# A change to a kernel

A Trainium2 kernel in raw Bass. Each change is traced through the code before it is run; then its result is given, and at the end why.

## The inputs

From the reference program:

~~~python
kernel_name = 'mk_conv_attn_hybrid_d2_conv_nchw128_r2_6cfd5d'
~~~

The reference program's inputs, by name, type and shape:

~~~text
x: float32 [2, 64, 32, 32]
L0_conv_Wq: float32 [64, 64]
L0_conv_bq: float32 [64]
L0_conv_Wk: float32 [64, 64]
L0_conv_bk: float32 [64]
L0_conv_Wv: float32 [64, 64]
L0_conv_bv: float32 [64]
L0_conv_Wo: float32 [64, 64]
L0_conv_bo: float32 [64]
L0_conv_gn_w: float32 [64]
L0_conv_gn_b: float32 [64]
L1_attn_v_matrix: float32 [4, 8, 1, 64, 64]
L1_attn_q_matrix: float32 [4, 8, 1, 64, 64]
L1_ffn_router_w: float32 [64, 8]
L1_ffn_router_b: float32 [8]
L1_ffn_expert_w: float32 [8, 64, 64]
L1_ffn_expert_b: float32 [8, 64]
~~~

## The kernel

This version passes the check below. Parts that the changes do not touch are left out, as marked.

~~~python
from contextlib import ExitStack
from concourse import mybir
ALU = mybir.AluOpType
ACT = mybir.ActivationFunctionType
AX_X = mybir.AxisListType.X
AX_XY = mybir.AxisListType.XY
AX_XYZ = mybir.AxisListType.XYZ
F32 = mybir.dt.float32
F32R = mybir.dt.float32r
BF16 = mybir.dt.bfloat16
U32 = mybir.dt.uint32
P = 128
B = 2
C = 64
N = 1024
H = 8
DH = C // H
NH = 512
HALVES = N // NH
TT = N // P
QB = 256
QT = QB // P
PP = H // 2
BLOCKS = [(b, pp, qh) for b in range(B) for pp in range(PP) for qh in range(HALVES)]
UNITS = TT * len(BLOCKS)
HT = NH // P
VW = 32
LAYERS = 4
NHEAD = 8
E = 8
SCALE = float(DH) ** -0.5
EPS = 1e-5
PARTS = 3
HG = 4
MAX_ROW = 96
SPLIT = 2
OPERAND_LOADS = 10
COMBOS = SPLIT * SPLIT
HEAD_AT = 64
TOP_ROW = COMBOS * DH
HALF_ROWS = 64
SCORE_ROWS = TOP_ROW + SPLIT
CHUNKS = (("q", 0), ("k", 0), ("k", 1), ("q", 1))
BY_POOL_CHUNK = 3
WARM_COLS = 256
SMALL_BANK = 3
TOGETHER = 2
RUNS = UNITS // TOGETHER
RUNS_OF = TT // TOGETHER
LEAD = TT + 2
CATCH_UP = (1, 2, 3)
FILL_FROM = 7
FILL = 8
QK1_RUNS = (1, 2)
DIRECT = 2
NORM_LAG = 3
NORM_AFTER = 5
LAST = len(BLOCKS) - 1
ATTN_T_BANKS = (2, 0, 2)
ST_BANKS = (4, 5, 6)
PV_BANK = 7
P_RING = 8
IN_REST = 11
PROJ_BANKS = (1, 3)
CEN_BANKS = (0, 2, 4, 5)
QUARTER = N // P // 4
LN1_ORDER = (2, 3, 0, 1)
PIECES = ((0, 4), (4, 6), (6, 8))
YT_BANKS = (6, 7, 0, 1)
GT_BANKS = (2, 5)
GB_BANKS = (3, 4, 0, 1, 5)
MOE_BANKS = (6, 7)
OUT_PIECES = ((0, NH), (NH, NH + QB), (NH + QB, N))
GB_LAG = 4
MOE = [(c, b, k) for c in range(2) for k in range(E // 2) for b in range(B)]
BY_POOL = [i for i in range(len(MOE)) if i % 3 == 1]
BY_DVE = [i for i in range(len(MOE)) if i not in BY_POOL]
SCALED = 6
def conv_attn_hybrid_kernel(nc, x, wqk, sel, wv, wo, cols, bv_row, vt, q_pairs, router, expw, expb, rb_row, consts, cbf, ones, out):
    with ExitStack() as ctx:
        def sb(name, shape, dt=F32):
            return ctx.enter_context(nc.sbuf_tensor(name, shape, dt))
        def sem(name):
            return ctx.enter_context(nc.semaphore(name))
        parts_dram = nc.dram_tensor("parts_scratch", (B, SPLIT, P, N), F32, kind="Internal").ap()
        max_dram = nc.dram_tensor("max_scratch", (len(BLOCKS), SPLIT * 2 * HT, P), F32, kind="Internal").ap()
        psum = ctx.enter_context(nc.psum_tensor("psum", [P, 8, 512], F32))
        cen2 = psum[:, 2:6, :].rearrange("p a (h n) -> p (a h) n", h=2)
        x_sb = sb("x_sb", [P, N])
        wqk_sb = sb("wqk_sb", [P, B, P])
        wv_sb = sb("wv_sb", [P, P])
        w_rep = sb("w_rep", [P, 2, P])
        eye_rep = sb("eye_rep", [P, 2, P])
        tops = sb("tops", [P, 2])
        rep_cols = sb("rep_cols", [P, 6])
        idle = sb("idle", [P, P], BF16)
        wo_sb = sb("wo_sb", [P, P])
        cols_sb = sb("cols_sb", [P, 4])
        bv_sb = sb("bv_sb", [P, P])
        vt_sb = sb("vt_sb", [P, LAYERS, 2, NHEAD // 2 * C])
        q_pair = sb("q_pair", [P, LAYERS, NHEAD // 2, C])
        rw_sb = sb("rw_sb", [P, B * E])
        expw_sb = sb("expw_sb", [P, E // 2, C])
        expb_sb = sb("expb_sb", [P, P])
        rb_sb = sb("rb_sb", [P, E])
        consts_sb = sb("consts_sb", [P, 6, P])
        eye2_sb = sb("eye2_sb", [P, C])
        ident, centre, neg_avg, avg, diag_mask, ident_n = (consts_sb[:, i, :] for i in range(6))
        weight_sb = sb("weight_sb", [P, E])
        cbf_sb = sb("cbf_sb", [P, 1 + B * E // 2, P], BF16)
        ident_bf = cbf_sb[:, 0, :]
        select = cbf_sb[:, 1:, :]
        early = sb("early", [P, 8 * N])
        part = [early[:, 2 * s * N:2 * (s + 1) * N].rearrange("p (b n) -> p b n", b=B) for s in range(SPLIT)]
        rest = early[:, 4 * N:6 * N].rearrange("p (b n) -> p b n", b=B)
        rep_part = early[:, 6 * N:8 * N].rearrange("p (i n) -> p i n", n=NH)
        rep_q1 = sb("rep_q1", [P, NH])
        warm = sb("warm", [P, 2])
        qop = sb("qop", [P, B * PP, N], F32R)
        kop = sb("kop", [P, B * PP, N], F32R)
        v_aug = sb("v_aug", [P, TT, B, H, VW])
        negmax = sb("negmax", [P, 2, 2 * HT])
        max_part = sb("max_part", [P, 2, SPLIT, 2 * HT])
        max_wide = sb("max_wide", [P, HT, P], F32R)
        ident_r = sb("ident_r", [P, P], F32R)
        max_row = sb("max_row", [SPLIT * 2 * HT, 2, P])
        probs = sb("probs", [P, P_RING, 2, NH])
        o_sb = sb("o_sb", [P, 2, QB])
        o_tok = sb("o_tok", [P, 2, HT * 2, DH + 1])
        rden = sb("rden", [P, 2, HT, 2])
        attn = sb("attn", [P, TT, B, C])
        spare_q = early
        y = spare_q[:, 0:2 * N].rearrange("p (t b u c) -> p t b u c", t=TT, b=B, u=2)
        yt2 = spare_q[:, 2 * N:4 * N].rearrange("p (b n) -> p b n", b=B)
        res = spare_q[:, 4 * N:5 * N]
        scaled = spare_q[:, 5 * N:5 * N + SCALED * NH].rearrange("p (i n) -> p i n", n=NH)
        spare = probs[:].rearrange("p u j n -> p (u j n)").rearrange("p (a n) -> p a n", n=N)
        aff, t1, z_t, t2 = (spare[:, i, :] for i in range(4))
        gate_copy = spare[:, 4, :].rearrange("p (i n) -> p i n", n=NH)
        z, sq = (spare[:, i, :].rearrange("p (t c) -> p t c", c=P) for i in (6, 7))
        attn_t = sb("attn_t", [P, N])
        fill = attn_t[0:SPLIT, :].rearrange("p (v n) -> p v n", v=2)
        bn = sb("bn", [P, N // QB, 6])
        mv = sb("mv", [P, 2])
        neg_mean, mean_b, diff, dev, grstd, gain, shift = (sb(n, [P, 1]) for n in ("neg_mean", "mean_b", "diff", "dev", "grstd", "gain", "shift"))
        ssq = sb("ssq", [P, TT * B])
        rstd = sb("rstd", [P, TT * B])
# ... lines 148 to 153 left out
        u_l = sb("u_l", [P, P])
        tt_l = sb("tt_l", [P, P])
        tt_f = sb("tt_f", [P, P])
        cen_rw = sb("cen_rw", [P, P + B * E])
        lg = sb("lg", [P, TT * B, E])
        lg2 = sb("lg2", [P, TT * B, E])
        m1 = sb("m1", [P, TT * B])
        m2 = sb("m2", [P, TT * B])
        cand = sb("cand", [P, TT * B, E])
        pick = sb("pick", [P, TT * B])
        hot1 = sb("hot1", [P, TT * B, E])
        hot2 = sb("hot2", [P, TT * B, E])
        dlt = sb("dlt", [P, TT * B])
        ed = sb("ed", [P, TT * B])
        gate1 = sb("gate1", [P, TT * B])
        gates = sb("gates", [P, TT * B, E])
        gate_rest = sb("gate_rest", [P, TT * B, E])
        gate_part = sb("gate_part", [P, TT, P], BF16)
        gate_t = sb("gate_t", [P, N], BF16)
        expb_part = sb("expb_part", [P, 3, P], BF16)
        expb_rest = sb("expb_rest", [P, P])
        names = (
            "warm w_rep_zero in_x0 in_x1 in_w in_cols in_eye in_wqk1 in_v in_c in_bv idle_ready eye_rep_ready tops_zero marks_ready w_rep_ready  fill_ready padded in_fill "
            "small_full rep_cols_ready rep_full rep_act rep_dve rep_pool first_row_in ident_r_ready v_out parts0 parts0_in parts1 in_rest v_ready qk_full v_full "
            "slot_full slot_free st_full st_done rden_ready normed last_full last_normed attn_t_full attn_t_copied pv_done o_copied out_written pool_chain max_split max_out "
            "dve_chain proj_full crw_full crw_ready mean_ready mean_full dev_ready var_full "
            "aff_ready affine_done t1_ready cen1_full sq1_ready z_ready gram0_full zt_full zt_ready gv_full gv_act gv_dve "
            "m_full w_ready u_full u_ready tt_full tt_ready gram_full gram_ready attn2_full t2_ready cen2_full sq2_ready "
            "y_ready yt_full yt_ready logits_read delta_ready exp2_ready gate_zeroed gate_split gt_full "
            "gt0_ready var_ready root_ready rstd_ready gt1_ready gb_full gb_copied scaled_dve scaled_pool moe_done out_done expb_split").split()
        S = {n: sem(n) for n in names}
        ops_in = [sem(f"ops_in{slot}") for slot in range(B * PP)]
        mrow_in = [sem(f"mrow_in{i}") for i in range(2)]
        parts_out = [sem(f"parts_out{b}") for b in range(B)]
        def max_jobs(g):
            start = LEAD + TOGETHER * (g + sum(e < g for e in CATCH_UP))
            return [v for v in range(start, start + TOGETHER * (1 + (g in CATCH_UP))) if v < UNITS]
        def max_of(v):
            blk, k = divmod(v, TT)
            return blk, k // 2, 1 - k % 2
        def scores_of(g):
            a, b = TOGETHER * g, TOGETHER * g + 1
            return [(a, 0), (b, 0), (a, 1), (b, 1)] if max_jobs(g) else [(a, 0), (a, 1), (b, 0), (b, 1)]
        def block_of_rows(g):
            blk = (g + 3) // RUNS_OF
            return blk if (g + 3) % RUNS_OF == 0 and DIRECT <= blk <= LAST else None
        def block_of_output(g):
            blk = (g - 1) // RUNS_OF - 1
            return blk if (g - 1) % RUNS_OF == 0 and 0 <= blk < LAST else None
        ST_JOBS = [("max_r", 0, 0)]
# ... lines 204 to 214 left out
        def st_bank(q):
            return ST_BANKS[q % len(ST_BANKS)]
        block = ctx.enter_context(nc.Block())
        @block.sync
        def _(sp):
            sp.dma_start(x_sb[:, 0:NH], x[:, 0:NH]).then_inc(S["in_x0"], 16)
            sp.dma_start(wqk_sb[:, 0, :], wqk[:, 0, :]).then_inc(S["in_w"], 16)
            sp.dma_start(consts_sb[:, 0, :], consts[:, 0:P]).then_inc(S["in_eye"], 16)
            sp.dma_start(cols_sb[:], cols).then_inc(S["in_cols"], 16)
            sp.dma_start(x_sb[:, NH:], x[:, NH:]).then_inc(S["in_x1"], 16)
            sp.dma_start(wv_sb[:], wv).then_inc(S["in_v"], 16)
            sp.dma_start(bv_sb[:], bv_row).then_inc(S["in_bv"], 16)
            sp.dma_start(wqk_sb[:, 1, :], wqk[:, 1, :]).then_inc(S["in_wqk1"], 16)
            def ones_rows(b):
                sp.wait_ge(S["fill_ready"], 1)
                sp.wait_ge(S["padded"], 2 * (b + 1))
                slots = slice(1, PP) if b == 0 else slice(PP, B * PP)
                for i in range(2):
                    at = HEAD_AT * i + TOP_ROW
                    sp.dma_start(kop[at:at + SPLIT, slots, :].rearrange("p a (c n) -> p (a c) n", n=NH).bitcast(F32),
                                 fill[:, 0:1, :].broadcast_to([SPLIT, HALVES * (slots.stop - slots.start), NH])
                                 ).then_inc(S["in_fill"], 16)
            def store_parts(b):
                sp.wait_ge(S[f"parts{b}"], HALVES)
                for s in range(SPLIT):
                    sp.dma_start(parts_dram[b, s, :, :], part[s][:, b, :]).then_inc(parts_out[b], 16)
            def operands(slot):
                b, pp = divmod(slot, PP)
                sp.wait_ge(parts_out[b], 16 * SPLIT)
                rows = parts_dram[b].rearrange("s (d v) n -> (s d) v n", d=DH)
                for i in range(2):
                    q, k = 2 * pp + i, H + 2 * pp + i
                    for op, v, at, first, size in ((qop, q, 0, 0, 2 * DH), (kop, k, 0, 0, 2 * DH),
                                                   (qop, q, 2 * DH, 0, 2 * DH), (kop, k, 2 * DH, DH, DH),
                                                   (kop, k, 3 * DH, 0, DH)):
                        to = HEAD_AT * i + at
                        sp.dma_start(op[to:to + size, slot, :].bitcast(F32),
                                     rows[first:first + size, v, :]).then_inc(ops_in[slot], 16)
            def max_rows(i):
                b, pp, qh = BLOCKS[i]
                sp.wait_ge(S["st_done"], st_index["max_t", i, 0] + 1)
                sp.dma_start(max_dram[i], max_row[:, i % 2, :]).then_inc(S["max_out"], 16)
                sp.wait_ge(S["max_out"], 16 * (i - DIRECT + 1))
                rows = max_dram[i].rearrange("(s i t) n -> i s (t n)", s=SPLIT, i=2)
                for h in range(2):
                    at = HEAD_AT * h + TOP_ROW
                    sp.dma_start(qop[at:at + SPLIT, b * PP + pp, qh * NH:(qh + 1) * NH].bitcast(F32),
                                 rows[h]).then_inc(mrow_in[i % 2], 16)
            ones_rows(0)
            store_parts(0)
            operands(1)
            operands(2)
            max_rows(2)
            operands(3)
            store_parts(1)
            max_rows(3)
            ones_rows(1)
            sp.dma_start(consts_sb[:, 1:, :], consts[:, P:6 * P].rearrange("p (a n) -> p a n", n=P)).then_inc(S["in_rest"], 16)
            sp.dma_start(cbf_sb[:], cbf.rearrange("p (a n) -> p a n", n=P)).then_inc(S["in_c"], 16)
            max_rows(4)
            operands(4)
            max_rows(5)
            operands(5)
            max_rows(6)
            operands(6)
            max_rows(7)
            operands(7)
            for at, source in ((weight_sb[:], consts[:, 6 * P:6 * P + E]), (cen_rw[:, 0:P], consts[:, P:2 * P]),
                               (rw_sb[:], router), (wo_sb[:], wo), (expw_sb[:], expw), (expb_sb[:], expb),
                               (rb_sb[:], rb_row),
                               (eye2_sb[:], consts[:, 6 * P + E:])):
                sp.dma_start(at, source).then_inc(S["in_rest"], 16)
            max_rows(8)
            sp.dma_start(vt_sb[:], vt).then_inc(S["in_rest"], 16)
            max_rows(9)
            sp.dma_start(q_pair[:], q_pairs).then_inc(S["in_rest"], 16)
            for i in range(10, len(BLOCKS)):
                max_rows(i)
            for n, (first, end) in enumerate(OUT_PIECES):
                sp.wait_ge(S["out_done"], n + 1)
                sp.dma_start(out[:, first:end], res[:, first:end]).then_inc(S["out_written"], 16)
            sp.wait_ge(S["out_written"], 16 * len(OUT_PIECES))
        @block.tensor
        def _(pe):
# ... lines 299 to 302 left out
            def rep_constants():
                pe.wait_ge(S["eye_rep_ready"], 1)
                pe.wait_ge(S["in_cols"], 16)
                for w in range(2):
                    last = nc.tensor.matmul(psum[:, SMALL_BANK, w:w + 1], eye_rep[:, w, :], cols_sb[:, 0:1],
                                            start=True, stop=True, skip_group_check=True)
                last.then_inc(S["small_full"], 1)
            pe.wait_ge(S["w_rep_ready"], 1)
            for i, (what, hf) in enumerate(CHUNKS):
# ... lines 312 to 314 left out
                if i == 0:
                    rep_constants()
            def queries_and_keys(b, hf, bank):
                return nc.tensor.matmul(psum[:, bank, :], wqk_sb[:, b, :], x_sb[:, hf * NH:(hf + 1) * NH],
                                        start=True, stop=True)
            def v_tiles(first):
                c = first // 4
                for t in range(first, first + 2):
                    last = nc.tensor.matmul(psum[:, 6 + c, (t % 4) * P:(t % 4 + 1) * P], x_sb[:, t * P:(t + 1) * P],
                                            wv_sb[:], start=True, stop=True, skip_group_check=True)
                if first % 4 == 2:
                    last.then_inc(S["v_full"], 1)
            def max_half(v, c):
                blk, t, h = max_of(v)
                b, pp, qh = BLOCKS[blk]
                at = slice(HEAD_AT * h, HEAD_AT * h + HALF_ROWS)
                if c == 0:
                    if v >= 2:
                        pe.wait_ge(S["slot_free"], v - 1)
                    if v == 0:
                        pe.wait_ge(S["rep_cols_ready"], 2)
# ... lines 336 to 338 left out
                    if v % (HALVES * TT) == 0 and blk:
                        pe.wait_ge(S["in_fill"], 32 * (b + 1))
                        pe.wait_ge(ops_in[b * PP + pp], 16 * OPERAND_LOADS)
                elif v == 0:
                    pe.wait_ge(S["rep_dve"], 3)
                last = nc.tensor.matmul(psum[:, 2 * (v % 2) + c, :],
                                        qop[at, b * PP + pp, qh * NH + t * P:qh * NH + (t + 1) * P],
                                        kop[at, b * PP + pp, c * NH:(c + 1) * NH], start=True, stop=True)
                if c == HALVES - 1:
                    last.then_inc(S["slot_full"], 1)
            def st_free(job):
                q = st_index[job]
                if q >= len(ST_BANKS):
                    pe.wait_ge(S["st_done"], q - len(ST_BANKS) + 1)
                return st_bank(q)
            def scores(u, h):
                blk, mt = divmod(u, TT)
                b, pp, qh = BLOCKS[blk]
                if mt == 0:
                    if blk < DIRECT and h == 0:
                        pe.wait_ge(S["first_row_in"], blk + 1)
                    elif blk < DIRECT:
                        pe.wait_ge(S["st_done"], st_index["max_r", blk, 0] + 1)
                    else:
                        pe.wait_ge(mrow_in[blk % 2], 32 * ((blk - DIRECT) // 2 + 1))
                if u == 0 and h == 0:
                    pe.wait_ge(S["v_out"], 1)
                bank = st_free(("scores", u, h))
                at = slice(HEAD_AT * h, HEAD_AT * h + HALF_ROWS)
                nc.tensor.matmul(psum[:, bank, :], kop[at, b * PP + pp, mt * P:(mt + 1) * P],
                                 qop[at, b * PP + pp, qh * NH:(qh + 1) * NH],
                                 start=True, stop=True).then_inc(S["st_full"], 1)
            def rows_of_max(blk):
                pe.wait_ge(S["max_split"], blk + 1)
                bank = st_free(("max_r", blk, 0))
                for t in range(HT):
                    last = nc.tensor.matmul(psum[:, bank, t * P:(t + 1) * P], max_wide[:, t, :], ident_r[:],
                                            start=True, stop=True, skip_group_check=True)
                last.then_inc(S["st_full"], 1)
            def fill():
                for _ in range(FILL):
                    nc.tensor.matmul(psum[:, ST_BANKS[1], 0:P], idle[:, 0:P], idle[:],
                                     start=True, stop=True, skip_group_check=True)
            def maxima_to_rows(blk):
                pe.wait_ge(S["max_split"], blk + 1)
                bank = st_free(("max_t", blk, 0))
                nc.tensor.transpose(psum[0:SPLIT * 2 * HT, bank, 0:P], max_part[:, blk % 2, :, :],
                                    ident).then_inc(S["st_full"], 1)
            def output_to_tokens(blk, bank):
                pe.wait_ge(S["o_copied"], blk + 1)
                for q in range(QT):
                    last = nc.tensor.transpose(psum[:, bank, q * P:(q + 1) * P],
                                               o_sb[:, blk % 2, q * P:(q + 1) * P], ident)
                return last
            def attn_to_channels(i):
                if i == 0:
                    pe.wait_ge(S["slot_free"], UNITS)
                    pe.wait_ge(S["normed"], LAST)
                else:
                    pe.wait_ge(S["last_normed"], 1)
                    pe.wait_ge(S["attn_t_copied"], i - 1)
                for q, tile in enumerate(range(*PIECES[i])):
                    last = nc.tensor.transpose(psum[:, ATTN_T_BANKS[i], q * P:(q + 1) * P], attn[:, tile, :, :], ident)
                last.then_inc(S["attn_t_full"], 1)
            def values(u):
                blk, mt = divmod(u, TT)
                b, pp, qh = BLOCKS[blk]
                pe.wait_ge(S["st_done"], max(st_index["scores", u, h] for h in range(2)) + 1)
                if mt == 0 and blk:
                    pe.wait_ge(S["o_copied"], blk)
                if u == 0:
                    pe.wait_ge(S["v_ready"], 1)
                for y in range(2):
                    for h in range(2):
                        j = 2 * y + h
                        last = nc.tensor.matmul(psum[j * VW:(j + 1) * VW, PV_BANK, 0:QB].rearrange("p (x n) -> p x n", x=2),
                                                v_aug[:, mt, b, 2 * pp + h, :],
                                                probs[:, u % P_RING, h, :].rearrange("p (x y n) -> p x y n", x=2, y=2)[:, :, y, :],
                                                start=mt == 0, stop=mt == TT - 1, skip_group_check=True)
                last.then_inc(S["pv_done"], 1)
            def keep_warm(n, bank):
                for _ in range(n):
                    nc.tensor.matmul(psum[:, bank, 0:WARM_COLS], ident_bf, cbf_sb[:, 1:1 + WARM_COLS // P, :],
                                     start=True, stop=True, skip_group_check=True)
            def project(i):
                first, end = PIECES[i]
                pe.wait_ge(S["attn_t_copied"], i + 1)
                if i == 0:
                    pe.wait_ge(S["in_rest"], 16 * IN_REST)
                    pe.wait_ge(S["in_c"], 16)
                nc.tensor.matmul(psum[:, PROJ_BANKS[first // 4], first % 4 * P:(first % 4 + end - first) * P], wo_sb[:],
                                 attn_t[:, first * P:end * P], start=True, stop=True,
                                 skip_group_check=True).then_inc(S["proj_full"], 1)
            for v in range(LEAD):
# ... lines 433 to 436 left out
                elif 3 <= v < FILL_FROM:
# ... lines 438 to 440 left out
                    elif v == 5:
                        pe.wait_ge(S["rep_act"], len(CHUNKS) + 1)
                    v_tiles(2 * (v - 3))
                for c in range(HALVES):
# ... lines 445 to 450 left out
            for g in range(RUNS):
# ... lines 452 to 477 left out
                if g in QK1_RUNS:
                    hf = QK1_RUNS.index(g)
                    pe.wait_ge(S["in_wqk1"], 16)
                    queries_and_keys(1, hf, st_free(("qk", hf, 0))).then_inc(S["st_full"], 1)
                if g == RUNS_OF - 1:
                    rows_of_max(1)
                if block_of_output(g) is not None:
                    blk = block_of_output(g)
                    output_to_tokens(blk, st_free(("out_t", blk, 0))).then_inc(S["st_full"], 1)
                if g:
                    for u in range(TOGETHER * (g - 1) + bool(jobs), TOGETHER * g):
# ... lines 489 to 492 left out
            project(0)
            output_to_tokens(LAST, ATTN_T_BANKS[1]).then_inc(S["last_full"], 1)
            attn_to_channels(1)
            attn_to_channels(2)
# ... lines 497 to 581 left out
            def gates_over_rows(i):
# ... lines 583 to 590 left out
                elif r >= 0:
                    pe.wait_ge(S["gb_copied"], BY_POOL.index(r) + 1)
                nc.tensor.matmul(psum[:, GB_BANKS[i % len(GB_BANKS)], :], select[:, b * (E // 2) + k, :],
                                 gate_t[:, c * NH:(c + 1) * NH], start=True, stop=True).then_inc(S["gb_full"], 1)
            def expert_bias(c):
                for s in range(3):
                    nc.tensor.matmul(psum[:, MOE_BANKS[c], :], expb_part[:, s, :],
                                     gate_t[:, c * NH:(c + 1) * NH], start=s == 0, stop=False,
                                     skip_group_check=True)
            def experts(first):
                pair = range(first, first + B)
                for r in pair:
                    if r in BY_DVE:
                        pe.wait_ge(S["scaled_dve"], BY_DVE.index(r) + 1)
                    else:
                        pe.wait_ge(S["scaled_pool"], BY_POOL.index(r) + 1)
                for r in pair:
                    c, b, k = MOE[r]
                    nc.tensor.matmul(psum[b * C:(b + 1) * C, MOE_BANKS[c], :], expw_sb[:, k, :],
                                     scaled[:, r % SCALED, :], start=False, stop=k == E // 2 - 1,
                                     skip_group_check=True).then_inc(S["moe_done"], 1)
            for i in range(0, len(MOE) + GB_LAG, B):
                if i < len(MOE):
                    for n in range(B):
                        gates_over_rows(i + n)
                r = i - GB_LAG
                if r in (0, len(MOE) // 2):
                    expert_bias(MOE[r][0])
                if r >= 0:
                    experts(r)
        @block.gpsimd
        def _(pool):
            nc.gpsimd.memset(eye_rep[:], 0.0).then_inc(S["pool_chain"], 1)
            nc.gpsimd.memset(v_aug[:], 0.0).then_inc(S["pool_chain"], 1)
            pool.wait_ge(S["pool_chain"], 2)
            pool.wait_ge(S["in_eye"], 16)
            for w in range(2):
                for i in range(2):
                    nc.gpsimd.tensor_copy(
                        eye_rep[:, w, HEAD_AT * i:HEAD_AT * i + TOP_ROW].rearrange("p (r d) -> p r d", d=DH),
                        ident.rearrange("p (o d v) -> p o d v", o=1, d=DH)[:, :, :, w * H + i]
                        .broadcast_to([P, COMBOS, DH])).then_inc(S["pool_chain"], 1)
            pool.wait_ge(S["pool_chain"], 6)
            nc.gpsimd.memset(v_aug[:, :, :, :, DH:DH + 1], 1.0).then_inc(S["eye_rep_ready"], 1)
            pool.wait_ge(S["eye_rep_ready"], 1)
            nc.gpsimd.tensor_copy(ident_r[:], ident).then_inc(S["ident_r_ready"], 1)
            nc.gpsimd.memset(max_wide[:].bitcast(U32), 0).then_inc(S["ident_r_ready"], 1)
            pool.wait_ge(S["ident_r_ready"], 2)
            def pad(b):
                slots = slice(1, PP) if b == 0 else slice(PP, B * PP)
                for n, op in enumerate((qop, kop)):
                    nc.gpsimd.memset(op[:, slots, :].bitcast(U32), 0).then_inc(S["padded"], 1)
                    pool.wait_ge(S["padded"], 2 * b + n + 1)
            pad(0)
            for hf in range(HALVES):
                at = slice(hf * NH, (hf + 1) * NH)
                pool.wait_ge(S["parts0_in"], 2 * (hf + 1))
                nc.gpsimd.tensor_tensor(part[1][:, 0, at].bitcast(F32R), rest[:, 0, at], part[0][:, 0, at],
                                        ALU.subtract).then_inc(S["parts0"], 1)
            pool.wait_ge(S["rep_act"], len(CHUNKS) + 1)
            nc.gpsimd.tensor_tensor(qop[:, 0, NH:], rep_q1[:], rep_part[:, BY_POOL_CHUNK, :], ALU.add).then_inc(S["rep_pool"], 1)
            pool.wait_ge(S["v_out"], 2)
            pool.wait_ge(S["in_bv"], 16)
            v_at = v_aug[:, :, :, :, 0:DH].rearrange("p t b h d -> p t (b h) d")
            nc.gpsimd.tensor_tensor(v_at, v_at,
                                    bv_sb[:].rearrange("p (o h d) -> p o h d", o=1, d=DH).broadcast_to([P, TT, B * H, DH]),
                                    ALU.add).then_inc(S["v_ready"], 1)
            pool.wait_ge(S["v_ready"], 1)
            chain = [6]
            def link(ins):
                chain[0] += 1
                ins.then_inc(S["pool_chain"], 1)
                pool.wait_ge(S["pool_chain"], chain[0])
            split_done = {}
            def split(first, parts, rest_, last_inc):
                link(nc.gpsimd.tensor_copy(parts[0], first))
                link(nc.gpsimd.tensor_tensor(rest_, first, parts[0], ALU.subtract))
                link(nc.gpsimd.tensor_copy(parts[1], rest_))
                nc.gpsimd.tensor_tensor(parts[2], rest_, parts[1], ALU.subtract).then_inc(S[last_inc], 1)
                split_done[last_inc] = split_done.get(last_inc, 0) + 1
                pool.wait_ge(S[last_inc], split_done[last_inc])
            def normalize(blk):
                b, pp, qh = BLOCKS[blk]
                pool.wait_ge(S["rden_ready"], blk + 1)
                dst = attn[:, qh * HT:(qh + 1) * HT, b, pp * 2 * DH:(pp + 1) * 2 * DH]
                nc.gpsimd.tensor_tensor(dst.rearrange("p t (h d) -> p t h d", h=2),
                                        o_tok[:, blk % 2, :, 0:DH].rearrange("p (t h) d -> p t h d", h=2),
                                        rden[:, blk % 2, :, :].rearrange("p t (h o) -> p t h o", o=1)
                                        .broadcast_to([P, HT, 2, DH]), ALU.mult).then_inc(S["normed"], 1)
            for blk in range(len(BLOCKS)):
                if blk >= NORM_LAG:
                    normalize(blk - NORM_LAG)
                pool.wait_ge(S["slot_free"], TT * (blk + 1))
                i = blk % 2
                if blk < DIRECT:
                    if blk:
                        pool.wait_ge(S["st_full"], st_index["max_r", blk - 1, 0] + 1)
                    value = negmax[:, i, :].rearrange("p (h t o) -> p h t o", h=2, o=1)
                    wide = max_wide[:].rearrange("p t (h a) -> p h t a", h=2)
                    top = wide[:, :, :, TOP_ROW:TOP_ROW + 1]
                    link(nc.gpsimd.tensor_copy(top, value))
                    nc.gpsimd.tensor_tensor(wide[:, :, :, TOP_ROW + 1:TOP_ROW + 2], value, top.bitcast(F32),
                                            ALU.subtract).then_inc(S["max_split"], 1)
                else:
                    if blk >= DIRECT + 2:
                        pool.wait_ge(S["st_full"], st_index["max_t", blk - 2, 0] + 1)
                    link(nc.gpsimd.tensor_copy(max_part[:, i, 0, :].bitcast(F32R), negmax[:, i, :]))
                    nc.gpsimd.tensor_tensor(max_part[:, i, 1, :].bitcast(F32R), negmax[:, i, :], max_part[:, i, 0, :],
                                            ALU.subtract).then_inc(S["max_split"], 1)
                pool.wait_ge(S["max_split"], blk + 1)
                if blk == DIRECT:
                    nc.gpsimd.memset(gate_part[:].bitcast(U32), 0).then_inc(S["gate_zeroed"], 1)
                    pool.wait_ge(S["gate_zeroed"], 1)
                for hf in range(HALVES if blk == 1 else 0):
                    at = slice(hf * NH, (hf + 1) * NH)
                    pool.wait_ge(S["st_done"], st_index["qk", hf, 0] + 1)
                    link(nc.gpsimd.tensor_copy(part[0][:, 1, at].bitcast(F32R), rest[:, 1, at]))
                    nc.gpsimd.tensor_tensor(part[1][:, 1, at].bitcast(F32R), rest[:, 1, at], part[0][:, 1, at],
                                            ALU.subtract).then_inc(S["parts1"], 1)
                    pool.wait_ge(S["parts1"], hf + 1)
                    if hf == HALVES - 1:
                        pad(1)
                if blk == 11:
                    pool.wait_ge(S["in_rest"], 16 * IN_REST)
                    split(expb_sb[:], [expb_part[:, s, :] for s in range(3)], expb_rest[:], "expb_split")
            for blk in range(len(BLOCKS) - NORM_LAG, LAST):
                normalize(blk)
            for n, i in enumerate(BY_POOL):
                c, b, k = MOE[i]
                pool.wait_ge(S["gb_copied"], n + 1)
                if i >= SCALED:
                    pool.wait_ge(S["moe_done"], i - SCALED + 1)
                if n == 0:
                    pool.wait_ge(S["yt_ready"], 4)
                nc.gpsimd.tensor_tensor(scaled[:, i % SCALED, :], gate_copy[:, n % 2, :],
                                        yt2[:, b, c * NH:(c + 1) * NH], ALU.mult).then_inc(S["scaled_pool"], 1)
                pool.wait_ge(S["scaled_pool"], n + 1)
        @block.scalar
        def _(act):
# ... lines 730 to 753 left out
            def copy_output(blk):
                act.wait_ge(S["pv_done"], TT * (blk + 1))
                if blk >= 2:
                    act.wait_ge(S["st_full"], st_index["out_t", blk - 2, 0] + 1)
                nc.scalar.activation(o_sb[:, blk % 2, :], psum[:, PV_BANK, 0:QB], ACT.Copy).then_inc(S["o_copied"], 1)
            for q, (kind, n, h) in enumerate(ST_JOBS):
                act.wait_ge(S["st_full"], q + 1)
                bank = st_bank(q)
                if kind == "scores":
                    if n >= P_RING:
                        act.wait_ge(S["pv_done"], n - P_RING + 1)
                    last = nc.scalar.activation(probs[:, n % P_RING, h, :], psum[:, bank, :], ACT.Exp, scale=SCALE)
                elif kind == "max_r":
                    b, pp, qh = BLOCKS[n]
                    for i in range(2):
                        at = HEAD_AT * i + TOP_ROW
                        last = nc.scalar.activation(qop[at:at + SPLIT, b * PP + pp, qh * NH:(qh + 1) * NH],
                                                    psum[at:at + SPLIT, bank, :], ACT.Copy)
                        if i == 0:
                            last.then_inc(S["first_row_in"], 1)
                elif kind == "max_t":
                    if n >= DIRECT + 2:
                        act.wait_ge(mrow_in[n % 2], 32 * ((n - DIRECT) // 2))
                    last = nc.scalar.activation(max_row[:, n % 2, :], psum[0:SPLIT * 2 * HT, bank, 0:P], ACT.Copy)
                elif kind == "qk":
                    last = nc.scalar.activation(rest[:, 1, n * NH:(n + 1) * NH], psum[:, bank, :], ACT.Identity,
                                                bias=cols_sb[:, 0:1])
                else:
                    if n >= 2:
                        act.wait_ge(S["normed"], n - 1)
                    last = nc.scalar.activation(o_tok[:, n % 2, :, :],
                                                psum[:, bank, 0:QT * P].rearrange("p (a v) -> p a v", v=VW)[:, :, 0:DH + 1],
                                                ACT.Copy)
                last.then_inc(S["st_done"], 1)
                if kind == "scores" and (n, h) == (TOGETHER * (n // TOGETHER) + 1, 1):
                    g = n // TOGETHER
                    if g >= RUNS_OF and g % RUNS_OF == 0:
# ... lines 791 to 795 left out
            def roots(i, n):
                act.wait_ge(S["var_ready"], i + 1)
                nc.scalar.activation(root[:, 0:n], var_eps[:, 0:n], ACT.Sqrt).then_inc(S["root_ready"], 1)
# ... lines 799 to 849 left out
        def _(dve):
            V = nc.vector
            chain = [0]
            def link(ins):
                chain[0] += 1
                ins.then_inc(S["dve_chain"], 1)
                dve.wait_ge(S["dve_chain"], chain[0])
# ... lines 857 to 890 left out
            def denominators(blk):
                dve.wait_ge(S["st_done"], st_index["out_t", blk, 0] + 1)
                if blk >= 2:
                    dve.wait_ge(S["normed"], blk - 1)
                V.reciprocal(rden[:, blk % 2, :, :].rearrange("p t h -> p (t h)"),
                             o_tok[:, blk % 2, :, DH]).then_inc(S["rden_ready"], 1)
            for v in range(UNITS):
                blk, t, h = max_of(v)
                i, bank = blk % 2, 2 * (v % 2)
                if v % TT == 0 and blk >= 2:
                    dve.wait_ge(S["max_split"], blk - 1)
                dve.wait_ge(S["slot_full"], v + 1)
                V.tensor_reduce(negmax[:, i, h * HT + t:h * HT + t + 1],
                                psum[:, bank:bank + 2, :].rearrange("p a n -> p (a n)"), AX_X, ALU.max,
                                negate=True).then_inc(S["slot_free"], 1)
                if v % TT == NORM_AFTER and blk >= NORM_LAG:
                    denominators(blk - NORM_LAG)
            for blk in range(len(BLOCKS) - NORM_LAG, LAST):
                denominators(blk)
            def project_statistics(i):
                first, end = PIECES[i]
                dve.wait_ge(S["attn_t_full"], i + 1)
                V.tensor_copy(attn_t[:, first * P:end * P],
                              psum[:, ATTN_T_BANKS[i], 0:(end - first) * P]).then_inc(S["attn_t_copied"], 1)
                dve.wait_ge(S["proj_full"], i + 1)
                for n in range(first // QT, end // QT):
                    at = n * QB % NH
                    last = V.bn_stats(bn[:, n, :], psum[:, PROJ_BANKS[n * QB // NH], at:at + QB])
                link(last)
            project_statistics(0)
            dve.wait_ge(S["last_full"], 1)
            b, pp, qh = BLOCKS[LAST]
            o = psum[:, ATTN_T_BANKS[1], 0:QT * P].rearrange("p (t h v) -> p t h v", t=HT, h=2)
            dve.wait_ge(S["normed"], LAST)
            link(V.reciprocal(rden[:, LAST % 2, :, :], o[:, :, :, DH]))
            V.tensor_tensor(attn[:, qh * HT:(qh + 1) * HT, b, pp * 2 * DH:(pp + 1) * 2 * DH]
                            .rearrange("p t (h d) -> p t h d", h=2), o[:, :, :, 0:DH],
                            rden[:, LAST % 2, :, :].rearrange("p t (h o) -> p t h o", o=1).broadcast_to([P, HT, 2, DH]),
                            ALU.mult).then_inc(S["last_normed"], 1)
            project_statistics(1)
            project_statistics(2)
# ... lines 932 to 939 left out
            def reciprocal_root(i, variance, scale, out, n):
                v, y0, w = var_eps[:, 0:n], root[:, 0:n], newton[:, 0:n]
                V.tensor_scalar(v, variance, scale, EPS, ALU.mult, ALU.add).then_inc(S["var_ready"], 1)
                dve.wait_ge(S["var_ready"], i + 1)
                dve.wait_ge(S["root_ready"], i + 1)
                link(V.reciprocal(y0, y0))
                link(V.tensor_tensor(w, y0, y0, ALU.mult))
                link(V.scalar_tensor_tensor(out=w, in0=w, scalar=-0.5, in1=v, op0=ALU.mult, op1=ALU.mult))
                return V.scalar_tensor_tensor(out=out, in0=w, scalar=1.5, in1=y0, op0=ALU.add, op1=ALU.mult)
# ... lines 949 to 954 left out
            def quarter(i):
                return slice(i * QB, (i + 1) * QB)
# ... lines 957 to 966 left out
            def token_rstd(norm):
                for n, i in enumerate(LN1_ORDER if norm == 1 else range(4)):
                    dve.wait_ge(S[f"sq{norm}_ready"], n + 1)
                    last = V.tensor_reduce(ssq[:, 4 * i:4 * i + 4],
                                           sq[:, QUARTER * i:QUARTER * (i + 1), :].rearrange("p t (b c) -> p (t b) c", b=B),
                                           AX_X, ALU.add)
                link(last)
                return reciprocal_root(norm, ssq[:], 1.0 / C, rstd[:], TT * B)
# ... lines 975 to 1003 left out
            def halves(step):
                for c in range(2):
                    dve.wait_ge(S["dve_chain"], chain[0] - 1)
                    chain[0] += 1
                    step(c).then_inc(S["dve_chain"], 1)
            def of(v, c):
                return v[:, c * G8:(c + 1) * G8]
            def over_e(v, c):
                return of(v, c).rearrange("p (a o) -> p a o", o=1).broadcast_to([P, G8, E])
            def over_tokens(v):
                return v[:].rearrange("p (o e) -> p o e", o=1).broadcast_to([P, G8, E])
# ... lines 1015 to 1021 left out
            def one_hot_of_largest(logits, largest, hot):
                halves(lambda c: V.tensor_reduce(of(largest, c), of(logits, c), AX_X, ALU.max))
                halves(lambda c: V.tensor_tensor(of(cand, c), of(logits, c), over_e(largest, c), ALU.is_equal))
                halves(lambda c: V.tensor_tensor(of(cand, c), of(cand, c), over_tokens(weight_sb), ALU.mult))
                halves(lambda c: V.tensor_reduce(of(pick, c), of(cand, c), AX_X, ALU.max))
                halves(lambda c: V.tensor_tensor(of(hot, c), over_tokens(weight_sb), over_e(pick, c), ALU.is_equal))
# ... lines 1028 to 1030 left out
            one_hot_of_largest(lg2, m2, hot2)
            V.tensor_tensor(dlt[:], m2[:], m1[:], ALU.subtract).then_inc(S["delta_ready"], 1)
            dve.wait_ge(S["exp2_ready"], 1)
            link(V.tensor_scalar(gate1[:], ed[:], 1.0, None, ALU.add))
# ... lines 1035 to 1039 left out
            def by_tile(v, c):
                return of(v, c).rearrange("p (t b) e -> p t (b e)", b=B)
            def gp(s, c):
                return gate_part[:, c * TT // 2:(c + 1) * TT // 2, s * B * E:(s + 1) * B * E]
# ... lines 1044 to 1046 left out
            for c in range(2):
                dve.wait_ge(S["dve_chain"], chain[0] - 1 + c)
                V.tensor_tensor(gp(2, c), by_tile(gate_rest, c), gp(1, c), ALU.subtract).then_inc(S["gate_split"], 1)
            dve.wait_ge(S["gt_full"], 1)
            V.tensor_copy(gate_t[:, 0:NH], psum[:, GT_BANKS[0], 0:NH // 2].bitcast(BF16)).then_inc(S["gt0_ready"], 1)
            for n, i in enumerate(BY_DVE):
# ... lines 1053 to 1059 left out
                if i == BY_DVE[-3]:
                    dve.wait_ge(S["moe_done"], len(MOE) // 2)
                    V.tensor_tensor(res[:, 0:NH], psum[:, MOE_BANKS[0], :], t2[:, 0:NH], ALU.add).then_inc(S["out_done"], 1)
            dve.wait_ge(S["moe_done"], len(MOE))
            for first, end in OUT_PIECES[1:]:
                V.tensor_tensor(res[:, first:end], psum[:, MOE_BANKS[1], first - NH:end - NH], t2[:, first:end],
                                ALU.add).then_inc(S["out_done"], 1)
def kernel(**inputs):
# ... lines 1068 to 1072 left out
    def diag(a, n=B):
        out = np.zeros((n * a.shape[0], n * a.shape[1]), a.dtype)
        for i in range(n):
            out[i * a.shape[0]:(i + 1) * a.shape[0], i * a.shape[1]:(i + 1) * a.shape[1]] = a
        return out
    x = get["x"].reshape(P, N)
    def by_channel(q, k):
        return np.stack([q, k]).reshape(2, H, DH, -1).transpose(2, 0, 1, 3).reshape(P, -1)
# ... lines 1081 to 1084 left out
    cols = np.stack([by_channel(get["bq"], get["bk"])[:, 0]] + [np.tile(get[n], B) for n in ("bo", "gn_w", "gn_b")], 1)
    bv_row = np.broadcast_to(np.tile(get["bv"], B), (P, P))
    v, q = get["attn_v_matrix"][:, :, 0], get["attn_q_matrix"][:, :, 0]
    by_parity = v.reshape(LAYERS, NHEAD // 2, 2, C, C)
    vt = np.tile(by_parity.transpose(4, 0, 2, 1, 3).reshape(C, LAYERS, 2, NHEAD // 2 * C), (B, 1, 1, 1))
# ... lines 1090 to 1093 left out
    expb[:3 * B * E] = np.tile(diag(get["ffn_expert_b"]), (3, 1))
# ... lines 1095 to 1099 left out
    consts = np.concatenate([eye, centre, -avg, avg, diag(np.ones((C, C), f32)), eye * (N * NHEAD),
                             np.broadcast_to(np.arange(E, 0, -1, dtype=f32), (P, E)), np.tile(np.eye(C, dtype=f32), (B, 1))], 1)
# ... lines 1102 to 1119 left out
    for name, a in dict(x=x, wqk=wqk, sel=take.astype(bf), wv=diag(get["Wv"].T.copy()), wo=diag(get["Wo"].T.copy()), cols=cols, bv_row=bv_row, vt=vt,
# ... lines 1121 to 1124 left out
        args.append(nc.dram_tensor(f"in_{name}", a.shape, mybir.dt.from_np(a.dtype), kind="ExternalInput").ap())
    args.append(nc.dram_tensor("out", (P, N), F32, kind="ExternalOutput").ap())
# ... lines 1127 to 1130 left out
~~~

## The check

Each version is built for the chip and then run in the instruction-level simulator with its race detector on. The run must end, and the outputs must be finite and agree with the reference within bounds. A version can fail by a data race, a semaphore race, a deadlock, NaN or inf, wrong values, a read of memory that it has not written, or a refusal by the build. The simulator fills memory that was never written with NaN and refuses most reads of bytes that still belong to an earlier tile. The race detector takes semaphore waits and drains, with what follows from them, as order. Queue order serves between TensorE's matmuls and transposes, except in the row-tile case below; on another engine it does not order a compute instruction's write after an earlier compute instruction's read, whatever the distance. It also counts as data races, when nothing orders them, two engines on one PSUM bank and 32-partition quadrant, reads included; two matmuls from different row tiles of one tiling mode into one bank and quadrant; and two Pool instructions in which different Q7 cores both read or both write the same 16 partitions, the cores being counted from each operand's start partition. A wait on an engine's compute instruction covers its earlier compute instructions. Most reads of SBUF or PSUM bytes last written under another tensor's name are refused, padding included.

## Change 1, to the kernel above

~~~diff
--- before.py
+++ after.py
@@ -83,7 +83,6 @@
         def sem(name):
             return ctx.enter_context(nc.semaphore(name))
         parts_dram = nc.dram_tensor("parts_scratch", (B, SPLIT, P, N), F32, kind="Internal").ap()
-        max_dram = nc.dram_tensor("max_scratch", (len(BLOCKS), SPLIT * 2 * HT, P), F32, kind="Internal").ap()
         psum = ctx.enter_context(nc.psum_tensor("psum", [P, 8, 512], F32))
         cen2 = psum[:, 2:6, :].rearrange("p a (h n) -> p (a h) n", h=2)
         x_sb = sb("x_sb", [P, N])
@@ -120,7 +119,7 @@
         kop = sb("kop", [P, B * PP, N], F32R)
         v_aug = sb("v_aug", [P, TT, B, H, VW])
         negmax = sb("negmax", [P, 2, 2 * HT])
-        max_part = sb("max_part", [P, 2, SPLIT, 2 * HT])
+        max_part = sb("max_part", [P, 2, 2, SPLIT, HT])
         max_wide = sb("max_wide", [P, HT, P], F32R)
         ident_r = sb("ident_r", [P, P], F32R)
         max_row = sb("max_row", [SPLIT * 2 * HT, 2, P])
@@ -175,7 +174,7 @@
         names = (
             "warm w_rep_zero in_x0 in_x1 in_w in_cols in_eye in_wqk1 in_v in_c in_bv idle_ready eye_rep_ready tops_zero marks_ready w_rep_ready  fill_ready padded in_fill "
             "small_full rep_cols_ready rep_full rep_act rep_dve rep_pool first_row_in ident_r_ready v_out parts0 parts0_in parts1 in_rest v_ready qk_full v_full "
-            "slot_full slot_free st_full st_done rden_ready normed last_full last_normed attn_t_full attn_t_copied pv_done o_copied out_written pool_chain max_split max_out "
+            "slot_full slot_free st_full st_done rden_ready normed last_full last_normed attn_t_full attn_t_copied pv_done o_copied out_written pool_chain max_split "
             "dve_chain proj_full crw_full crw_ready mean_ready mean_full dev_ready var_full "
             "aff_ready affine_done t1_ready cen1_full sq1_ready z_ready gram0_full zt_full zt_ready gv_full gv_act gv_dve "
             "m_full w_ready u_full u_ready tt_full tt_ready gram_full gram_ready attn2_full t2_ready cen2_full sq2_ready "
@@ -253,13 +252,10 @@
             def max_rows(i):
                 b, pp, qh = BLOCKS[i]
                 sp.wait_ge(S["st_done"], st_index["max_t", i, 0] + 1)
-                sp.dma_start(max_dram[i], max_row[:, i % 2, :]).then_inc(S["max_out"], 16)
-                sp.wait_ge(S["max_out"], 16 * (i - DIRECT + 1))
-                rows = max_dram[i].rearrange("(s i t) n -> i s (t n)", s=SPLIT, i=2)
                 for h in range(2):
                     at = HEAD_AT * h + TOP_ROW
                     sp.dma_start(qop[at:at + SPLIT, b * PP + pp, qh * NH:(qh + 1) * NH].bitcast(F32),
-                                 rows[h]).then_inc(mrow_in[i % 2], 16)
+                                 max_row[h * SPLIT * HT:(h + 1) * SPLIT * HT, i % 2, :]).then_inc(mrow_in[i % 2], 16)
             ones_rows(0)
             store_parts(0)
             operands(1)
@@ -382,7 +378,7 @@
             def maxima_to_rows(blk):
                 pe.wait_ge(S["max_split"], blk + 1)
                 bank = st_free(("max_t", blk, 0))
-                nc.tensor.transpose(psum[0:SPLIT * 2 * HT, bank, 0:P], max_part[:, blk % 2, :, :],
+                nc.tensor.transpose(psum[0:SPLIT * 2 * HT, bank, 0:P], max_part[:, blk % 2, :, :, :].rearrange("p h s t -> p (h s t)"),
                                     ident).then_inc(S["st_full"], 1)
             def output_to_tokens(blk, bank):
                 pe.wait_ge(S["o_copied"], blk + 1)
@@ -694,9 +690,10 @@
                 else:
                     if blk >= DIRECT + 2:
                         pool.wait_ge(S["st_full"], st_index["max_t", blk - 2, 0] + 1)
-                    link(nc.gpsimd.tensor_copy(max_part[:, i, 0, :].bitcast(F32R), negmax[:, i, :]))
-                    nc.gpsimd.tensor_tensor(max_part[:, i, 1, :].bitcast(F32R), negmax[:, i, :], max_part[:, i, 0, :],
-                                            ALU.subtract).then_inc(S["max_split"], 1)
+                    value = negmax[:, i, :].rearrange("p (h t) -> p h t", h=2)
+                    top, low = (max_part[:, i, :, k, :] for k in range(SPLIT))
+                    link(nc.gpsimd.tensor_copy(top.bitcast(F32R), value))
+                    nc.gpsimd.tensor_tensor(low.bitcast(F32R), value, top, ALU.subtract).then_inc(S["max_split"], 1)
                 pool.wait_ge(S["max_split"], blk + 1)
                 if blk == DIRECT:
                     nc.gpsimd.memset(gate_part[:].bitcast(U32), 0).then_inc(S["gate_zeroed"], 1)
~~~

### Trace

1. The diff, hunk by hunk.
 - `max_dram`, a DRAM scratch of (16, 16, 128), goes.
 - `max_part` becomes [P, 2, 2, SPLIT, HT], indexed (parity, head, split part, t). It stays at 32 fp32 per partition.
 - Semaphore `max_out` leaves `names`.
 - In `max_rows`, the store, its wait and the `rows` view go. Each of the two loads now takes `max_row[h * 8:(h + 1) * 8, i % 2, :]` and still increments `mrow_in[i % 2]`.
 - `maxima_to_rows` transposes `max_part` through a `p (h s t)` view.
 - The Pool split writes `top` and `low`, strided views of `max_part`.

2. Pool operands. `negmax[:, i, h * HT + t]` is written by the DVE reduce, so `value = ...rearrange("p (h t) -> p h t", h=2)` has shape [128, 2, 4] with steps 4 and 1. `max_part[:, i, :, k, :]` has shape [128, 2, 4] with head step 8, t step 1 and offset 16i + 4k. For i=0, k=0 it covers elements 0-3 and 8-11; for k=1, elements 4-7 and 12-15. The two interleave without overlap and fill all 16. Bitcasting fp32 to F32R keeps 4 bytes, so the strides stand. All operands are SBUF with partitions from dim 0, as Pool requires.

3. Pool ordering. Does the subtract read `top` too soon? The copy is wrapped in `link`, which increments `pool_chain` and waits for it. The second instruction follows that completion and increments `max_split`, followed by `pool.wait_ge(S["max_split"], blk + 1)`. The number of `link` calls in the maximum split of a block is still one, and each raises `chain[0]` and the semaphore together, so the two keep in step. Closed. Reuse of a parity: at blk=4, `st_full` must reach the index of `("max_t", 2, 0)` plus 1, so the transpose that read parity 0 is complete. At blk=15 it is `max_t` 13. These guards are unchanged, and the new views stay inside the parity.

4. Transpose. `max_part[:, blk % 2, :, :, :]` has dims h step 8, s step 4, t step 1, contiguous, so `p (h s t)` is [128, 16] with unit step. Input partitions number 128, `ident` is [128, 128], and the output `psum[0:16, bank, 0:P]` is 16 by 128 fp32, 512 bytes in one bank. Output row = 8h + 4s + t. Both Pool halves are complete before it: `pe.wait_ge(S["max_split"], blk + 1)` is met by the second instruction, which came after the wait on the first. All 16 columns are written, so no unwritten element enters.

5. ACT copy. `max_row[:, n % 2, :]` receives rows 0..15 from PSUM in the same order, then `st_done` rises. `sp.wait_ge(S["st_done"], st_index["max_t", i, 0] + 1)` still precedes the DMAs, so the copy is visible to them.

6. DMA values. For h=0 the source is partitions 0-7, for h=1 partitions 8-15, each 128 floats at parity i % 2. The destination is `qop[at:at + 2, slot, qh * 512:(qh + 1) * 512]` with at = 32 or 96. Both sides hold 1024 elements. In source order element (4s + t, n) is number 512s + 128t + n; in destination order that number is row s, column 128t + n. Formerly `rows[h]` was `s (t n)` of rows numbered s, i, t, which gives the same mapping. First block i=2: BLOCKS[2] = (0, 1, 0), slot 1, columns 0-511. Middle i=9: (1, 0, 1), slot 4, columns 512-1023. Last i=15: (1, 3, 1), slot 7, columns 512-1023. Values agree.

7. DMA legality. Source shape [8, 128] meets destination [2, 512]; would the build refuse it? Each side is a plain pattern with dim 0 on partitions and a contiguous second dim, so neither steps partitions in a later dim, which the Trainium skill (DMA: Bandwidth & Descriptors) warns against. That page picks the engine count from the sizes of both sides' slowest dims separately, largest k dividing both: here 8 and 2 give k = 2. Each engine then has four source rows and one destination row, 512 elements each. Descriptor counts are tiny. No dtype cast: both are F32 after `bitcast`. SP issues it and SBUF to SBUF is within a DMA's reach. No printed copy shows the builder comparing shapes or only counts, and the Trainium skill does not say, so some doubt stays here.

8. Does ACT overwrite `max_row` while the new DMAs read it? Formerly `max_out` proved the store read; now the loads are the readers. For n=4, `act.wait_ge(mrow_in[0], 32 * 1)`: both loads of block 2 give 16 each, so 32 means both complete. For n=5, `mrow_in[1]` at 32 covers block 3. For n=9, 32 * 3 = 96 covers blocks 3, 5 and 7. For n=15, 32 * 6 = 192 covers blocks 3, 5, 7, 9, 11 and 13. Blocks 2 and 3 write fresh halves. The line closes the hazard in full.

9. Can increments of a later block fill an earlier wait on `mrow_in`? Two loads share it, but waits ask for the full 32 of the pair. Block 4's loads need `st_done` of `max_t` 4, and that ACT copy waits for 32 on `mrow_in[0]` first. So block 4 cannot increment before block 2 is complete. The PE wait `32 * ((blk - DIRECT) // 2 + 1)` is 32 for blk=2 and 224 for blk=15, the seven pairs 3..15. No mixed count.

10. Does the removed `max_out` wait protect `qop`? The max matmuls read rows 32 and 33 of each head half over the block's columns, and need the zeros there. The DMA follows `st_done` of `max_t`, behind `max_split` i+1, behind `slot_free` at TT * (i + 1), which covers every max matmul of block i. The other qh uses other columns. The zero fill is ordered too: `ones_rows(0)` waits `padded` 2 before `max_rows(2)`, and `ones_rows(1)` waits 4 before `max_rows(8)`. `operands` writes rows 0-31 and 64-95, apart from 32-33 and 96-97. PE reads the new rows only after `mrow_in`.

11. Deadlock and leftovers. SP loses one wait per block and gains none, so no cycle is added. No printed line names `max_out` or `max_dram` after the edit; left-out lines cannot be judged. SP no longer pauses between the loads and later `operands`, but those have their own `parts_out` waits and disjoint destinations.

12. Weighing. Layout, transpose order, counts and reuse all agree. The riskiest new access is the direct DMA read of `max_row`, closed against reuse by `act.wait_ge(mrow_in[n % 2], 32 * ((n - DIRECT) // 2))`. The residual risk is a build refusal of an [8, 128] to [2, 512] copy; nothing printed supports one. The forecast is a pass.

Verdict before the run: it passes the check (chance of passing: 84 in 100).

### Result

The version passed the check.

## Why change 1 passed

A near version was refused by the build:

~~~text
AssertionError: Cannot rearrange SBTensorHandle or PSumTensorHandle across different partitions
  line 1126, in kernel: conv_attn_hybrid_kernel(nc, *args)
  line 217, in conv_attn_hybrid_kernel: @block.sync
  line 265, in _: max_rows(2)
  line 260, in max_rows: .rearrange("(s t) n -> s t n", s=SPLIT)).then_inc(mrow_in[i % 2], 16)
~~~

From that version to this one:

~~~diff
--- before.py
+++ after.py
@@ -255,8 +255,6 @@
                 for h in range(2):
                     at = HEAD_AT * h + TOP_ROW
-                    sp.dma_start(qop[at:at + SPLIT, b * PP + pp, qh * NH:(qh + 1) * NH].bitcast(F32)
-                                 .rearrange("s (t n) -> s t n", n=P),
-                                 max_row[h * SPLIT * HT:(h + 1) * SPLIT * HT, i % 2, :]
-                                 .rearrange("(s t) n -> s t n", s=SPLIT)).then_inc(mrow_in[i % 2], 16)
+                    sp.dma_start(qop[at:at + SPLIT, b * PP + pp, qh * NH:(qh + 1) * NH].bitcast(F32),
+                                 max_row[h * SPLIT * HT:(h + 1) * SPLIT * HT, i % 2, :]).then_inc(mrow_in[i % 2], 16)
             ones_rows(0)
             store_parts(0)
~~~

`max_rows` now reads eight partitions of `max_row` straight into two partitions of `qop`. Each side stays a plain pattern: source `max_row[h * SPLIT * HT:(h + 1) * SPLIT * HT, i % 2, :]` is [8, 128], destination [2, 512], both 1024 floats. Nothing reshapes the partition dimension, and the build takes the differing shapes.

The near version spelled out the match with `.rearrange("(s t) n -> s t n", s=SPLIT)` on `max_row`. That splits eight partitions into two dimensions, and the builder stopped there: "Cannot rearrange SBTensorHandle or PSumTensorHandle across different partitions". The rule comes from the message; the Trainium skill's DMA page supplies the reason, since an SBUF-side pattern takes its partition from dim 0 only.

Without that view, the order must be right in memory. The new `max_part` layout and `p (h s t)` put row 8h + 4s + t in `max_row`, so source element (4s + t, n) is number 512s + 128t + n, which is row s, column 128t + n of `qop`. The old route got this from `"(s i t) n -> i s (t n)"` on DRAM.

Reuse of a `max_row` half is held by `act.wait_ge(mrow_in[n % 2], 32 * ((n - DIRECT) // 2))`: 32 for n=4, 192 for n=15, both loads of every earlier block of that parity. The simulator pass says nothing about a chip run, which was not run.

The trace in hindsight. The forecast was right. Steps 4, 6 and 8 decided it: row order 8h + 4s + t, equal element numbering on both sides, and the wait that keeps `max_row` until both loads are complete. Recounted, the figures hold: 32, 96 and 192 for n=4, 9 and 15 in step 8, 32 and 224 in step 9, k = 2 from sizes 8 and 2 in step 7.

One sentence of step 11 is false, without effect on the forecast: the removed `max_out` wait stood between the store to `max_dram` and the loads, so SP never paused on it between the loads and later `operands`. Step 7 left open whether the build compares shapes; the result settles that the [8, 128] to [2, 512] copy is accepted and carries the right values in the simulator. Step 11 could not see the left-out lines for uses of `max_out` or `max_dram`; the build shows none breaks it.

To carry over. When a DRAM bounce is replaced by a direct SBUF-to-SBUF DMA that folds several partitions into fewer, check that no view splits the partition dimension, that the flat element order of both sides agrees, and that the source buffer's reuse waits for the loads that now read it.
